# A change to a kernel

A Trainium2 kernel in raw Bass. Each change is traced through the code before it is run; then its result is given, and at the end why.

## The inputs

From the reference program:

~~~python
kernel_name = 'mk_macaron_d1_jaxref_r8_4f4652'
~~~

The reference program's inputs, by name, type and shape:

~~~text
L0_attn_x: float32 [4, 256, 256]
L0_attn_Wr: float32 [256, 256]
L0_attn_Wk: float32 [256, 256]
L0_attn_Wv: float32 [256, 256]
L0_attn_Wg: float32 [256, 256]
L0_attn_Wo: float32 [256, 256]
L0_attn_time_decay: float32 [16, 16]
L0_attn_time_first: float32 [16, 16]
L0_attn_tm_k: float32 [256]
L0_attn_tm_v: float32 [256]
L0_attn_tm_r: float32 [256]
L0_attn_tm_g: float32 [256]
L0_attn_ln_w: float32 [256]
L0_attn_ln_b: float32 [256]
L0_ffn_gate_weight: float32 [16, 256]
L0_ffn_e_score_correction_bias: float32 [16]
L0_ffn_gate_proj: float32 [16, 176, 256]
L0_ffn_up_proj: float32 [16, 176, 256]
L0_ffn_down_proj: float32 [16, 256, 176]
L0_ffn_shared_gate_w: float32 [352, 256]
L0_ffn_shared_up_w: float32 [352, 256]
L0_ffn_shared_down_w: float32 [256, 352]
~~~

## The kernel

This version passes the check below. Parts that the changes do not touch are left out, as marked.

~~~python
from contextlib import ExitStack
import concourse.bass as bass
import numpy as np
from concourse import mybir
F32 = mybir.dt.float32
F32R = mybir.dt.float32r
ALU = mybir.AluOpType
ACT = mybir.ActivationFunctionType
AX_X = mybir.AxisListType.X
P = 128
BATCH, SEQ, C = 4, 256, 256
TOKENS = BATCH * SEQ
HALVES = 2
N = TOKENS // HALVES
HB = BATCH // HALVES
K = C // P
HEADS, D = 16, 16
E, I, GROUPS, TOP_GROUPS, TOP_K, N_SHARED = 16, 176, 4, 2, 6, 2
ROUTE_SCALE = 2.5
EPS = 1e-5
SHARED_TILES = -(-I * N_SHARED // P)
EXPERT_TILES = E * I // P
TILES = SHARED_TILES + EXPERT_TILES
PASSES = 2 * HALVES
STEPS = PASSES * TILES
WCOLS = 2 * K * P + C
# ... lines 27 to 34 stand in the diff
C_PAR = C_RSTG + TT * GROUPS
# ... lines 36 to 50 stand in the diff
    with ctx:
        def sb(name, shape, dt=F32):
            return ctx.enter_context(nc.sbuf_tensor(name, shape, dt))
        def pb(name, shape):
            return ctx.enter_context(nc.psum_tensor(name, shape, F32))
# ... lines 56 to 70 stand in the diff
        eps = sb("eps", [P, 1])
        lam = sb("lam", [P, K])
        decay = sb("decay", [P, K])
        decay_t = sb("decay_t", [P, K, N])
# ... lines 75 to 81 left out
        w_hi = sb("w_hi", [P, WR, WCOLS], F32R)
        w_lo = sb("w_lo", [P, WR, WCOLS], F32R)
        hf = sb("hf", [P, K, N])
        h_hi = sb("h_hi", [P, 2, K, N], F32R)
        h_lo = sb("h_lo", [P, 2, K, N], F32R)
        sil = sb("sil", [P, BR, N])
        inter = sb("inter", [P, BR, N])
        in_hi = sb("in_hi", [P, BR, N], F32R)
# ... lines 90 to 96 stand in the diff
        pair = sb("pair", [P, 2, TT * GROUPS, 2])
        g4 = sb("g4", [P, 8, TT, GROUPS])
        g1 = sb("g1", [P, 8, TT])
        rt = sb("rt", [P, 5, TT, E])
# ... lines 101 to 103 left out
        ha = sb("ha", [P, K, N])
        xx = sb("xx", [P, K, N])
        xm = sb("xm", [P, 2, K, N])
        xm_hi = sb("xm_hi", [P, 2, K, N], F32R)
        xm_lo = sb("xm_lo", [P, 2, K, N], F32R)
        proj = {m: sb(f"{m}_t", [P, K, N]) for m in MIX}
        v_hi, v_lo = xm_hi[:, 0], xm_lo[:, 0]
# ... lines 111 to 116 stand in the diff
        G = pb("G", [P, N])
        U = pb("U", [P, N])
        CB = pb("CB", [P, N])
        O = pb("O", [P, N])
        A = [pb("A0", [P, N]), pb("A1", [P, N])]
        c_loaded, aw_loaded, sel_loaded = sem("c_loaded"), sem("aw_loaded"), sem("sel_loaded")
        x_loaded = [sem(f"x_loaded{half}") for half in range(HALVES)]
        w_loaded = [sem(f"w_loaded{i}") for i in range(RAW)]
        eps_set, lam_done, decay_done, dt_set, dt_done = (
# ... lines 126 to 133 stand in the diff
        sil_done, up_done, scaled_done = sem("sil_done"), sem("up_done"), sem("scaled_done")
        in_hi_done, in_lo_done, ffn_added = sem("in_hi_done"), sem("in_lo_done"), sem("ffn_added")
        logits_done, tanh_done, route_step, comb_done, comb_tr, comb_t_done = (
            sem(n) for n in ("logits_done", "tanh_done", "route_step", "comb_done", "comb_tr", "comb_t_done"))
        xx_done, xm_done, xm_hi_done, xm_lo_done, proj_mm, proj_out = (
# ... lines 139 to 146 stand in the diff
        block = ctx.enter_context(nc.Block())
        def half_x(half):
            return x[:, :, half * N:(half + 1) * N]
        def over_k(ap):
            return ap.unsqueeze(1).broadcast_to([P, K, N])
        def experts_before(s):
# ... lines 153 to 163 stand in the diff
            for s in range(STEPS):
                if s >= RAW:
                    sp.wait_ge(w_lo_done, s - RAW + 1)
                sp.dma_start(w_raw[:, s % RAW, :], w_d[s % TILES]).then_inc(w_loaded[s % RAW], 16)
# ... lines 168 to 176 left out
        def _(pool):
# ... lines 178 to 185 left out
            def split_w(s):
                pool.wait_ge(w_loaded[s % RAW], 16 * (s // RAW + 1))
                pool.wait_ge(w_hi_done, s + 1)
                if s >= WR:
# ... lines 190 to 204 stand in the diff
            act.wait_ge(c_loaded, 16)
            td = cst[:, C_PAR:C_PAR + K]
            nc.scalar.activation(lam[:], td, ACT.Exp).then_inc(lam_done, 1)
# ... lines 208 to 222 stand in the diff
                    act.wait_ge(u_done, (p - 1) * TILES)
                nc.scalar.copy(h_hi[:, p % 2], hf[:]).then_inc(h_hi_done, 1)
            def route(p):
                act.wait_ge(logits_done, p + 1)
                if p:
                    act.wait_ge(comb_done, p)
                nc.scalar.activation(score[:], A[0][:, 0:TT * E].rearrange("p (t e) -> p t e", t=TT),
                                     ACT.Tanh, scale=0.5).then_inc(tanh_done, 1)
            def route_out(p):
                act.wait_ge(comb_tr, p + 1)
                if p >= 2:
                    act.wait_ge(cb_done, (p - 1) * EXPERT_TILES)
                nc.scalar.copy(comb_t[:, p % 2], A[1][0:2 * E, :]).then_inc(comb_t_done, 1)
# ... lines 236 to 253 left out
            def mix_high(a, m):
                i = len(MIX) * a + m
                act.wait_ge(xm_done, 2 * (i + 1))
                if i >= 2:
                    act.wait_ge(proj_mm, K * (i - 1))
                if m < 2 and a:
                    act.wait_ge(vb_done, UNITS * a)
                    act.wait_ge(wo_mm, K * a)
                nc.scalar.copy(xm_hi[:, m % 2], xm[:, m % 2]).then_inc(xm_hi_done, 1)
            def project_out(a, m):
                for k in range(K):
                    i = K * (len(MIX) * a + m) + k
                    act.wait_ge(proj_mm, i + 1)
                    if a:
                        act.wait_ge(o_gated, K)
                    func = ACT.Tanh if MIX[m] == "g" else ACT.Copy
                    nc.scalar.activation(proj[MIX[m]][:, k, :], A[k][:], func,
                                         scale=0.5 if MIX[m] == "g" else 1.0).then_inc(proj_out, 1)
# ... lines 272 to 279 stand in the diff
                    act.wait_ge(wo_mm, K * a + k + 1)
# ... lines 281 to 329 stand in the diff
            def link(ins):
# ... lines 331 to 360 stand in the diff
                nc.vector.tensor_tensor(h_lo[:, p % 2], hf[:], h_hi[:, p % 2].bitcast(F32),
                                        ALU.subtract).then_inc(h_lo_done, 1)
            def top(values, thr, k, resets, out, t1, t2, cnt):
# ... lines 364 to 368 left out
                link(nc.vector.tensor_reduce(cnt, out, AX_X, ALU.add))
                link(nc.vector.tensor_scalar(cnt, cnt, -1.0, float(k), ALU.mult, ALU.add))
                link(nc.vector.tensor_tensor_scan(t2.rearrange(flat), resets, t1.rearrange(flat), 0.0,
                                                  ALU.mult, ALU.add))
# ... lines 373 to 380 stand in the diff
                by_two = choice[:].rearrange("p t (g a b) -> p (t g) a b", g=GROUPS, b=2)
                link(nc.vector.tensor_tensor(pair[:, 0], by_two[:, :, :, 0], by_two[:, :, :, 1], ALU.max))
# ... lines 383 to 391 left out
                hi1, lo1, hi2, lo2, thr, cnt = (g1[:, i] for i in range(6))
# ... lines 393 to 396 left out
                link(nc.vector.tensor_tensor(lo1, lo1, lo2, ALU.max))
# ... lines 398 to 403 stand in the diff
                                             choice[:].rearrange("p t (g i) -> p (t g) i", g=GROUPS),
                                             in_group, ALU.mult))
                for tt in range(TT):
# ... lines 407 to 413 stand in the diff
                link(nc.vector.reciprocal(g1[:, 6], cnt))
                link(nc.vector.tensor_tensor(rt[:, 3], rt[:, 4],
                                             g1[:, 6].unsqueeze(2).broadcast_to([P, TT, E]), ALU.mult))
                link(nc.vector.tensor_scalar(rt[:, 4], rt[:, 3], ROUTE_SCALE, None, ALU.mult))
# ... lines 418 to 438 left out
            def shift(a):
# ... lines 440 to 442 left out
                nc.vector.tensor_tensor(x4[:, :, 1:SEQ], h4[:, :, 0:SEQ - 1], h4[:, :, 1:SEQ],
                                        ALU.subtract).then_inc(xx_done, 1)
                nc.vector.tensor_tensor(x4[:, :, 0:1], h4[:, :, 1:2], h4[:, :, 0:1],
                                        ALU.subtract).then_inc(xx_done, 1)
            def mix(a, m):
# ... lines 448 to 453 stand in the diff
                    dve.wait_ge(og_lo_done, a)
                for k in range(K):
# ... lines 456 to 465 stand in the diff
                                        ALU.add).then_inc(gate_sig, 1)
                for k in range(K):
# ... lines 468 to 478 stand in the diff
                                            ALU.mult).then_inc(diag_v, 1)
            def add_diag(a, k):
                i = K * a + k
                dve.wait_ge(red_done, UNITS * a + D * (k + 1))
                dve.wait_ge(diag_v, i + 1)
                nc.vector.tensor_tensor(ysb[:, k, :], O[:], ha[:, k, :], ALU.add).then_inc(o_added, 1)
                dve.wait_ge(o_added, i + 1)
# ... lines 486 to 513 stand in the diff
                                            ALU.mult, ALU.add).then_inc(z_step, 1)
                dve.wait_ge(z_step, K * (a + 1))
                for k in range(K):
                    xk = x[:, k, a * N:(a + 1) * N]
                    nc.vector.tensor_tensor(xk, xk, ha[:, k, :], ALU.add).then_inc(att_added, 1)
            dve.wait_ge(c_loaded, 16)
            dve.wait_ge(decay_done, 1)
            dve.wait_ge(dt_set, 2)
# ... lines 522 to 533 stand in the diff
                    if t == AT_SPLIT:
# ... lines 535 to 577 stand in the diff
            def three(out, w_h, w_l, m_h, m_l, first, last):
# ... lines 579 to 588 stand in the diff
                mm.then_inc(ln_var, 1)
            def logits(p):
                pe.wait_ge(ln_h, NORM[f"f{p}"] + 1)
                for tt in range(TT):
                    for k in range(K):
                        mm = nc.tensor.matmul(A[0][:, tt * E:(tt + 1) * E], hf[:, k, tt * P:(tt + 1) * P],
# ... lines 595 to 620 stand in the diff
                    return
                if t == SHARED_TILES:
                    pe.wait_ge(comb_t_done, p + 1)
# ... lines 624 to 627 left out
            def down(s):
# ... lines 629 to 633 left out
                for c in range(K):
                    at = 2 * K * P + c * P
                    mm = three(Y[:, c, :], w_hi[:, s % WR, at:at + P], w_lo[:, s % WR, at:at + P],
                               in_hi[:, s % BR, :], in_lo[:, s % BR, :], t == 0, t == TILES - 1)
                mm.then_inc(down_done, 1)
            def project(a, m):
                i = len(MIX) * a + m
                pe.wait_ge(xm_hi_done, i + 1)
                pe.wait_ge(xm_lo_done, i + 1)
                for c in range(K):
                    if m:
                        pe.wait_ge(proj_out, K * (i - 1) + c + 1)
                    for k in range(K):
                        cols = slice(c * P, (c + 1) * P)
                        mm = three(A[c][:], aw_hi[:, m, k, cols], aw_lo[:, m, k, cols],
                                   xm_hi[:, m % 2, k, :], xm_lo[:, m % 2, k, :], k == 0, k == K - 1)
                    mm.then_inc(proj_mm, 1)
            def diag(a):
                pe.wait_ge(ruk_done, K * (a + 1))
                for k in range(K):
                    pe.wait_ge(proj_out, K * len(MIX) * (a + 1))
                    nc.tensor.matmul(A[k][:], head_ones, xx[:, k, :], start=True, stop=True).then_inc(diag_mm, 1)
            def spread_v(a, n):
                i = UNITS * a + n
# ... lines 658 to 676 stand in the diff
                pe.wait_ge(kv_done, UNITS * (a + 1))
                for c in range(K):
                    for k in range(K):
                        cols = slice(c * P, (c + 1) * P)
                        mm = three(A[c][:], aw_hi[:, 4, k, cols], aw_lo[:, 4, k, cols],
                                   og_hi[:, k, :], og_lo[:, k, :], k == 0, k == K - 1)
# ... lines 683 to 754 stand in the diff
    exp = (np.arange(2 * E) % E)[:, None] == unit_expert[None, :]
    return c, sel, exp.astype(np.float32).reshape(2 * E, EXPERT_TILES, P)
# ... lines 757 to 769 left out
    c, sel, exp = constants()
# ... lines 771 to 785 left out
~~~

## The check

Each version is built for the chip and then run in the instruction-level simulator with its race detector on. The run must end, and the outputs must be finite and agree with the reference within bounds. A version can fail by a data race, a semaphore race, a deadlock, NaN or inf, wrong values, a read of memory that it has not written, or a refusal by the build. The simulator fills memory that was never written with NaN and refuses most reads of bytes that still belong to an earlier tile. The race detector takes semaphore waits and drains, with what follows from them, as order. Queue order serves between TensorE's matmuls and transposes, except in the row-tile case below; on another engine it does not order a compute instruction's write after an earlier compute instruction's read, whatever the distance. It also counts as data races, when nothing orders them, two engines on one PSUM bank and 32-partition quadrant, reads included; two matmuls from different row tiles of one tiling mode into one bank and quadrant; and two Pool instructions in which different Q7 cores both read or both write the same 16 partitions, the cores being counted from each operand's start partition. A wait on an engine's compute instruction covers its earlier compute instructions. Most reads of SBUF or PSUM bytes last written under another tensor's name are refused, padding included.

## Change 1, to the kernel above

~~~diff
--- before.py
+++ after.py
@@ -27,8 +27,7 @@
 TT = N // P
 UNITS = K * D
 RAW, WR, BR, PR = 3, 3, 2, 3
-C_ONES, C_HEAD, C_IDENT, C_RED = 0, P, 2 * P, 3 * P
-C_GATE = C_RED + D * P
+C_ONES, C_HEAD, C_IDENT, C_GATE = 0, P, 2 * P, 3 * P
 C_BIAS = C_GATE + K * E
 C_RSTE = C_BIAS + E
 C_RSTG = C_RSTE + TT * E
@@ -36,15 +35,20 @@
 PARAMS = ("time_decay", "time_first", "tm_v", "tm_k", "tm_r", "tm_g", "ln_w", "ln_b")
 C_END = C_PAR + K * len(PARAMS)
 MIX = ("v", "k", "r", "g")
-AT_SPLIT = 6
-AT_LN_NEXT, AT_ROUTE_NEXT = 12, 13
-AT_ATT_LN, AT_PROJ = 1, 2
-AT_UNITS, UNITS_PER_STEP = 6, 3
-AT_POST = AT_UNITS + -(-(UNITS + 2) // UNITS_PER_STEP)
-AT_OUT_LN = AT_POST + 1
-AT_FFN_LN = AT_OUT_LN + 1
-AT_ROUTE = AT_FFN_LN + 1
-assert AT_ROUTE < TILES
+AT_SPLIT, AT_NORM_B = 5, 8
+AT_NORM_A, AT_MIX, AT_PREP, AT_UNITS = 1, 3, 6, 7
+SLOTS_PER_STEP, SCAN_LAG, READ_LAG, SUM_LAG = 3, 1, 2, 4
+SLOTS = UNITS + SUM_LAG
+AT_OUT = AT_UNITS + -(-SLOTS // SLOTS_PER_STEP)
+AT_NORM_O, AT_NORM_F = AT_OUT + 1, AT_OUT + 3
+assert AT_NORM_F + 2 < TILES
+def route_part(s, part):
+    for p, first in ((1, AT_NORM_B + 2), (2, TILES + AT_NORM_F + 2), (3, 2 * TILES + AT_NORM_F + 2)):
+        if s == first + part:
+            return p
+    if s == part:
+        return 0
+    return None
 NORM = {"f0": 0, "f1": 1, "a0": 2, "o0": 3, "f2": 4, "a1": 5, "o1": 6, "f3": 7}
 def macaron(nc, x_d, w_d, aw_d, c_d, sel_d, exp_d, out_d):
     ctx = ExitStack()
@@ -56,15 +60,13 @@
         def sem(name):
             return ctx.enter_context(nc.semaphore(name))
         cst = sb("cst", [P, C_END])
-        sel_j = sb("sel_j", [P, D, P], F32R)
+        sel_j = sb("sel_j", [P, 2, D, P], F32R)
         sel_e = sb("sel_e", [2 * E, EXPERT_TILES, P], F32R)
         ones_c = cst[:, C_ONES:C_ONES + P]
         head_ones = cst[:, C_HEAD:C_HEAD + P]
         ident = cst[:, C_IDENT:C_IDENT + P]
         gate_t = cst[:, C_GATE:C_GATE + K * E].rearrange("p (k e) -> p k e", k=K)
         bias = cst[:, C_BIAS:C_BIAS + E]
-        def red_j(j):
-            return cst[:, C_RED + j * P:C_RED + (j + 1) * P]
         def par(name, k):
             at = C_PAR + K * PARAMS.index(name) + k
             return cst[:, at:at + 1]
@@ -90,7 +92,9 @@
         in_lo = sb("in_lo", [P, BR, N], F32R)
         xc = sb("xc", [P, K, N])
         sq = sb("sq", [P, K, N])
-        sd = sb("sd", [P, N])
+        var_t = sb("var_t", [P, N // 32, 32])
+        sd = sb("sd", [P, N // 32])
+        rsd = sb("rsd", [P, N // 32])
         rstd = sb("rstd", [P, N])
         score = sb("score", [P, TT, E])
         choice = sb("choice", [P, TT, E])
@@ -111,6 +115,7 @@
         kv = early[:, 0:2 * N].rearrange("p (r t) -> p r t", r=2)
         state = sb("state", [P, 2, N + 1])
         rs = early[:, 2 * N:].rearrange("p (r t) -> p r t", r=PR)
+        rs_hi, rs_lo = xm_hi[:, 1], xm_lo[:, 1]
         og, og_hi, og_lo = xm[:, 1], xm_hi[:, 1], xm_lo[:, 1]
         ysb = xm[:, 0]
         Y = pb("Y", [P, K, N])
@@ -126,8 +131,9 @@
             sem("eps_set"), sem("lam_done"), sem("decay_done"), sem("dt_set"), sem("dt_done"))
         state0_set = sem("state0_set")
         aw_hi_done, aw_lo_done = sem("aw_hi_done"), sem("aw_lo_done")
-        ln_mean, ln_xc, ln_sq, ln_var, ln_sd, ln_rstd, ln_h = (
-            sem(n) for n in ("ln_mean", "ln_xc", "ln_sq", "ln_var", "ln_sd", "ln_rstd", "ln_h"))
+        ln_mean, ln_xc, ln_sq, ln_var, ln_turned, ln_sd, ln_rsd, ln_rstd, ln_h = (
+            sem(n) for n in ("ln_mean", "ln_xc", "ln_sq", "ln_var", "ln_turned", "ln_sd", "ln_rsd",
+                             "ln_rstd", "ln_h"))
         h_hi_done, h_lo_done = sem("h_hi_done"), sem("h_lo_done")
         w_hi_done, w_lo_done = sem("w_hi_done"), sem("w_lo_done")
         g_done, u_done, cb_done, down_done = sem("g_done"), sem("u_done"), sem("cb_done"), sem("down_done")
@@ -139,8 +145,9 @@
             sem(n) for n in ("xx_done", "xm_done", "xm_hi_done", "xm_lo_done", "proj_mm", "proj_out"))
         gate_sig, ruk_done, r_masked, v_hi_done, v_lo_done, diag_mm, diag_v = (
             sem(n) for n in ("gate_sig", "ruk_done", "r_masked", "v_hi_done", "v_lo_done", "diag_mm", "diag_v"))
-        vb_done, kv_done, scan_done, rs_done, red_done, o_added, o_gated = (
-            sem(n) for n in ("vb_done", "kv_done", "scan_done", "rs_done", "red_done", "o_added", "o_gated"))
+        vb_done, kv_done, scan_done, rs_done, rs_hi_done, rs_lo_done, red_done, o_added, o_gated = (
+            sem(n) for n in ("vb_done", "kv_done", "scan_done", "rs_done", "rs_hi_done", "rs_lo_done",
+                             "red_done", "o_added", "o_gated"))
         og_hi_done, og_lo_done, wo_mm, y_out, z_step, att_added = (
             sem(n) for n in ("og_hi_done", "og_lo_done", "wo_mm", "y_out", "z_step", "att_added"))
         out_stored = sem("out_stored")
@@ -153,11 +160,11 @@
             return s // TILES * EXPERT_TILES + max(0, s % TILES - SHARED_TILES)
         def is_expert(s):
             return s % TILES >= SHARED_TILES
-        def units_of(p, t):
-            if p not in (1, 2) or not AT_UNITS <= t < AT_POST:
-                return range(0)
-            first = (t - AT_UNITS) * UNITS_PER_STEP
-            return range(first, min(first + UNITS_PER_STEP, UNITS + 2))
+        def slots_of(p, t):
+            if p not in (1, 2) or not AT_UNITS <= t < AT_OUT:
+                return ()
+            first = (t - AT_UNITS) * SLOTS_PER_STEP
+            return tuple(n for n in range(first, first + SLOTS_PER_STEP) if n < SLOTS)
         @block.sync
         def _(sp):
             sp.dma_start(half_x(0), x_d[:, :, 0:N]).then_inc(x_loaded[0], 16)
@@ -190,15 +197,57 @@
                     pool.wait_ge(down_done, s - WR + 1)
                 nc.gpsimd.tensor_tensor(w_lo[:, s % WR, :], w_raw[:, s % RAW, :],
                                         w_hi[:, s % WR, :].bitcast(F32), ALU.subtract).then_inc(w_lo_done, 1)
+            def mix_low(a, m):
+                i = len(MIX) * a + m
+                pool.wait_ge(xm_done, 2 * (i + 1))
+                pool.wait_ge(xm_hi_done, i + 1)
+                if i >= 2:
+                    pool.wait_ge(proj_mm, K * (i - 1))
+                if m < 2 and a:
+                    pool.wait_ge(vb_done, UNITS * a)
+                    pool.wait_ge(wo_mm, K * a)
+                nc.gpsimd.tensor_tensor(xm_lo[:, m % 2], xm[:, m % 2], xm_hi[:, m % 2].bitcast(F32),
+                                        ALU.subtract).then_inc(xm_lo_done, 1)
+            def v_low(a):
+                pool.wait_ge(v_hi_done, a + 1)
+                pool.wait_ge(proj_mm, K * len(MIX) * (a + 1))
+                nc.gpsimd.tensor_tensor(v_lo, proj["v"][:], v_hi.bitcast(F32), ALU.subtract).then_inc(v_lo_done, 1)
+            def slot(a, n):
+                n -= READ_LAG
+                if not 0 <= n < UNITS:
+                    return
+                i = UNITS * a + n
+                pool.wait_ge(rs_hi_done, i + 1)
+                if n >= 2:
+                    pool.wait_ge(red_done, i - 1)
+                nc.gpsimd.tensor_tensor(rs_lo[:, n % 2, :], rs[:, i % PR, :], rs_hi[:, n % 2, :].bitcast(F32),
+                                        ALU.subtract).then_inc(rs_lo_done, 1)
+            def og_low(a):
+                pool.wait_ge(og_hi_done, a + 1)
+                nc.gpsimd.tensor_tensor(og_lo, og, og_hi.bitcast(F32), ALU.subtract).then_inc(og_lo_done, 1)
             split_w(0)
             for s in range(STEPS):
-                if s + 1 < STEPS:
-                    split_w(s + 1)
+                p, t = divmod(s, TILES)
+                a, slots = p - 1, slots_of(p, t)
+                for n in slots[:1]:
+                    slot(a, n)
                 pool.wait_ge(in_hi_done, s + 1)
                 if s >= BR:
                     pool.wait_ge(down_done, s - BR + 1)
                 nc.gpsimd.tensor_tensor(in_lo[:, s % BR, :], inter[:, s % BR, :],
                                         in_hi[:, s % BR, :].bitcast(F32), ALU.subtract).then_inc(in_lo_done, 1)
+                if s + 1 < STEPS:
+                    split_w(s + 1)
+                for n in slots[1:]:
+                    slot(a, n)
+                if p in (1, 2):
+                    if AT_MIX <= t < AT_MIX + 2:
+                        for m in (2 * (t - AT_MIX), 2 * (t - AT_MIX) + 1):
+                            mix_low(a, m)
+                    if t == AT_PREP:
+                        v_low(a)
+                    if t == AT_OUT - 1:
+                        og_low(a)
         @block.scalar
         def _(act):
             act.dma_start(cst[:], c_d).then_inc(c_loaded, 16)
@@ -208,15 +257,16 @@
             act.wait_ge(lam_done, 1)
             nc.scalar.activation(decay[:], lam[:], ACT.Exp, scale=-1.0).then_inc(decay_done, 1)
             act.wait_ge(eps_set, 1)
-            def norm(n):
+            def norm_squares(n):
                 act.wait_ge(ln_xc, n + 1)
                 if n:
                     act.wait_ge(ln_var, n)
                 nc.scalar.activation(sq[:], xc[:], ACT.Square).then_inc(ln_sq, 1)
-                act.wait_ge(ln_var, n + 1)
+            def norm_root(n):
+                act.wait_ge(ln_turned, n + 1)
                 if n:
-                    act.wait_ge(ln_rstd, n)
-                nc.scalar.activation(sd[:], A[1][:], ACT.Sqrt, bias=eps[:, 0:1]).then_inc(ln_sd, 1)
+                    act.wait_ge(ln_rsd, n)
+                nc.scalar.activation(sd[:], var_t[:, :, 0], ACT.Sqrt, bias=eps[:, 0:1]).then_inc(ln_sd, 1)
             def h_high(p):
                 act.wait_ge(ln_h, NORM[f"f{p}"] + 1)
                 if p >= 2:
@@ -272,8 +322,18 @@
             def v_high(a):
                 act.wait_ge(proj_mm, K * len(MIX) * (a + 1))
                 nc.scalar.copy(v_hi, proj["v"][:]).then_inc(v_hi_done, 1)
+            def slot(a, n):
+                n -= READ_LAG
+                if not 0 <= n < UNITS:
+                    return
+                i = UNITS * a + n
+                act.wait_ge(rs_done, i + 1)
+                if n >= 2:
+                    act.wait_ge(red_done, i - 1)
+                nc.scalar.copy(rs_hi[:, n % 2, :], rs[:, i % PR, :]).then_inc(rs_hi_done, 1)
             def og_high(a):
                 act.wait_ge(o_gated, K * (a + 1))
+                act.wait_ge(red_done, UNITS * (a + 1))
                 nc.scalar.copy(og_hi, og).then_inc(og_hi_done, 1)
             def y_copy(a):
                 for k in range(K):
@@ -281,49 +341,61 @@
                     if a:
                         act.wait_ge(ln_xc, NORM["o0"] + 1)
                     nc.scalar.copy(ysb[:, k, :], A[k][:]).then_inc(y_out, 1)
-            norm(0)
+            norm_squares(0)
+            norm_root(0)
             h_high(0)
             w_high(0)
             route(0)
             for s in range(STEPS):
                 p, t = divmod(s, TILES)
+                a, slots = p - 1, slots_of(p, t)
                 if s + 1 < STEPS:
                     w_high(s + 1)
                 tile(s)
+                for n in slots[:1]:
+                    slot(a, n)
+                if (q := route_part(s, 3)) is not None:
+                    route_out(q)
                 tile_high(s)
-                if s == 0:
-                    route_out(0)
+                for n in slots[1:]:
+                    slot(a, n)
                 if p == 0:
                     if t == AT_SPLIT:
                         act.wait_ge(aw_loaded, 16)
                         nc.scalar.copy(aw_hi[:], aw_raw).then_inc(aw_hi_done, 1)
-                    if t == AT_LN_NEXT:
-                        norm(NORM["f1"])
+                    if t == AT_NORM_B:
+                        norm_squares(NORM["f1"])
+                    if t == AT_NORM_B + 1:
+                        norm_root(NORM["f1"])
                         h_high(1)
-                    if t == AT_ROUTE_NEXT:
-                        route(1)
-                        route_out(1)
                 if p in (1, 2):
-                    a = p - 1
-                    if t == AT_ATT_LN:
-                        norm(NORM[f"a{a}"])
-                    if AT_PROJ <= t < AT_PROJ + len(MIX):
-                        m = t - AT_PROJ
-                        mix_high(a, m)
-                        project_out(a, m)
-                        if m == len(MIX) - 1:
-                            v_high(a)
-                    if t == AT_POST:
+                    if t == AT_NORM_A:
+                        norm_squares(NORM[f"a{a}"])
+                    if t == AT_NORM_A + 1:
+                        norm_root(NORM[f"a{a}"])
+                    if AT_MIX <= t <= AT_MIX + 2:
+                        for m in (2 * (t - AT_MIX), 2 * (t - AT_MIX) + 1):
+                            if t > AT_MIX:
+                                project_out(a, m - 2)
+                            if t < AT_MIX + 2:
+                                mix_high(a, m)
+                    if t == AT_PREP:
+                        v_high(a)
+                    if t == AT_OUT - 1:
                         og_high(a)
+                    if t == AT_OUT:
                         y_copy(a)
-                    if t == AT_OUT_LN:
-                        norm(NORM[f"o{a}"])
-                    if t == AT_FFN_LN:
-                        norm(NORM[f"f{p + 1}"])
+                    if t == AT_NORM_O:
+                        norm_squares(NORM[f"o{a}"])
+                    if t == AT_NORM_O + 1:
+                        norm_root(NORM[f"o{a}"])
+                    if t == AT_NORM_F:
+                        norm_squares(NORM[f"f{p + 1}"])
+                    if t == AT_NORM_F + 1:
+                        norm_root(NORM[f"f{p + 1}"])
                         h_high(p + 1)
-                    if t == AT_ROUTE:
-                        route(p + 1)
-                        route_out(p + 1)
+                if s and (q := route_part(s, 0)) is not None:
+                    route(q)
         @block.vector
         def _(dve):
             steps = [0]
@@ -331,30 +403,41 @@
                 steps[0] += 1
                 ins.then_inc(route_step, 1)
                 dve.wait_ge(route_step, steps[0])
-            def norm(n, src, dst):
+            def norm_center(n, src):
                 dve.wait_ge(ln_mean, n + 1)
                 if n:
                     dve.wait_ge(ln_sq, n)
                     dve.wait_ge(ln_h, n)
                 nc.vector.tensor_tensor(xc[:], src, over_k(A[0][:]), ALU.subtract).then_inc(ln_xc, 1)
+            def norm_scale(n, dst):
+                dve.wait_ge(ln_var, n + 1)
+                if n:
+                    dve.wait_ge(ln_sd, n)
+                nc.vector.transpose(var_t[:].rearrange("p a b -> p (a b)"), A[1][:]).then_inc(ln_turned, 1)
                 dve.wait_ge(ln_sd, n + 1)
-                nc.vector.reciprocal(rstd[:], sd[:]).then_inc(ln_rstd, 1)
+                if n:
+                    dve.wait_ge(ln_rstd, n)
+                nc.vector.reciprocal(rsd[:], sd[:]).then_inc(ln_rsd, 1)
+                dve.wait_ge(ln_rsd, n + 1)
+                if n:
+                    dve.wait_ge(ln_h, n)
+                nc.vector.transpose(rstd[:].rearrange("p (a b) -> p a b", b=32),
+                                    rsd[:].unsqueeze(2).broadcast_to([P, N // 32, 32])).then_inc(ln_rstd, 1)
                 dve.wait_ge(ln_rstd, n + 1)
                 dve.wait_ge(ln_xc, n + 1)
-                dve.wait_ge(ln_sq, n + 1)
                 nc.vector.tensor_tensor(dst, xc[:], over_k(rstd[:]), ALU.mult).then_inc(ln_h, 1)
-            def ffn_norm(p):
+            def ffn_center(p):
+                if p < 2:
+                    dve.wait_ge(x_loaded[p], 16)
+                else:
+                    dve.wait_ge(att_added, K * (p - 1))
+                norm_center(NORM[f"f{p}"], half_x(p % HALVES))
+            def ffn_scale(p):
                 if p:
                     dve.wait_ge(logits_done, p)
                     dve.wait_ge(h_hi_done, p)
                     dve.wait_ge(h_lo_done, p)
-                if p == 0:
-                    dve.wait_ge(x_loaded[0], 16)
-                elif p == 1:
-                    dve.wait_ge(x_loaded[1], 16)
-                else:
-                    dve.wait_ge(att_added, K * (p - 1))
-                norm(NORM[f"f{p}"], half_x(p % HALVES), hf[:])
+                norm_scale(NORM[f"f{p}"], hf[:])
                 dve.wait_ge(h_hi_done, p + 1)
                 if p >= 2:
                     dve.wait_ge(u_done, (p - 1) * TILES)
@@ -373,8 +456,10 @@
                 link(nc.vector.tensor_tensor(t2, t2, cnt.unsqueeze(2).broadcast_to([P, TT, n]), ALU.is_le))
                 link(nc.vector.tensor_tensor(t1, t1, t2, ALU.mult))
                 link(nc.vector.tensor_tensor(out, out, t1, ALU.add))
-            def route(p):
+            def choose_groups(p):
                 dve.wait_ge(tanh_done, p + 1)
+                if p:
+                    dve.wait_ge(comb_done, p)
                 link(nc.vector.tensor_scalar(score[:], score[:], 0.5, 0.5, ALU.mult, ALU.add))
                 link(nc.vector.tensor_tensor(choice[:], score[:], bias.unsqueeze(1).broadcast_to([P, TT, E]),
                                              ALU.add))
@@ -398,6 +483,7 @@
                 link(nc.vector.tensor_tensor(hi1, hi1, hi2, ALU.min))
                 link(nc.vector.tensor_tensor(thr, hi1, lo1, ALU.max))
                 top(gs, thr, TOP_GROUPS, cst[:, C_RSTG:C_RSTG + TT * GROUPS], g4[:, 4], g4[:, 5], g4[:, 6], cnt)
+            def choose_experts(p):
                 in_group = g4[:, 4].rearrange("p t g -> p (t g)").unsqueeze(2).broadcast_to(
                     [P, TT * GROUPS, E // GROUPS])
                 link(nc.vector.tensor_tensor(rt[:, 0].rearrange("p t (g i) -> p (t g) i", g=GROUPS),
@@ -407,7 +493,9 @@
                     ins = nc.vector.max(out=top8[:, tt, :], in_=rt[:, 0, tt, :])
                     link(ins)
                 top(rt[:, 0], top8[:, :, TOP_K - 1], TOP_K, cst[:, C_RSTE:C_RSTE + TT * E],
-                    rt[:, 1], rt[:, 2], rt[:, 3], cnt)
+                    rt[:, 1], rt[:, 2], rt[:, 3], g1[:, 5])
+            def weigh_experts(p):
+                cnt = g1[:, 5]
                 link(nc.vector.tensor_tensor(rt[:, 4], rt[:, 1], score[:], ALU.mult))
                 link(nc.vector.tensor_reduce(cnt, rt[:, 4], AX_X, ALU.add))
                 link(nc.vector.tensor_scalar(cnt, cnt, 1e-20, None, ALU.add))
@@ -448,6 +536,7 @@
                 i = len(MIX) * a + m
                 dve.wait_ge(xx_done, 2 * (a + 1))
                 if i >= 2:
+                    dve.wait_ge(xm_hi_done, i - 1)
                     dve.wait_ge(xm_lo_done, i - 1)
                 if m == 1 and a:
                     dve.wait_ge(og_hi_done, a)
@@ -456,10 +545,6 @@
                     nc.vector.scalar_tensor_tensor(
                         out=xm[:, m % 2, k, :], in0=xx[:, k, :], scalar=par(f"tm_{MIX[m]}", k),
                         in1=ha[:, k, :], op0=ALU.mult, op1=ALU.add).then_inc(xm_done, 1)
-                dve.wait_ge(xm_hi_done, i + 1)
-                dve.wait_ge(xm_done, 2 * (i + 1))
-                nc.vector.tensor_tensor(xm_lo[:, m % 2], xm[:, m % 2], xm_hi[:, m % 2].bitcast(F32),
-                                        ALU.subtract).then_inc(xm_lo_done, 1)
             def before_units(a):
                 dve.wait_ge(proj_out, K * len(MIX) * (a + 1))
                 nc.vector.tensor_scalar(proj["g"][:], proj["g"][:], 0.5, 0.5, ALU.mult,
@@ -468,11 +553,10 @@
                     nc.vector.scalar_tensor_tensor(
                         out=xx[:, k, :], in0=proj["r"][:, k, :], scalar=par("time_first", k),
                         in1=proj["k"][:, k, :], op0=ALU.mult, op1=ALU.mult).then_inc(ruk_done, 1)
-                dve.wait_ge(v_hi_done, a + 1)
-                nc.vector.tensor_tensor(v_lo, proj["v"][:], v_hi.bitcast(F32), ALU.subtract).then_inc(v_lo_done, 1)
                 dve.wait_ge(ruk_done, K * (a + 1))
                 nc.vector.memset(proj["r"][:].rearrange("p k (b t) -> p (k b) t", t=SEQ)[:, :, 0:1],
                                  0.0).then_inc(r_masked, 1)
+            def own_value(a):
                 for k in range(K):
                     dve.wait_ge(diag_mm, K * a + k + 1)
                     nc.vector.tensor_tensor(ha[:, k, :], A[k][:], proj["v"][:, k, :],
@@ -486,28 +570,40 @@
                 dve.wait_ge(gate_sig, a + 1)
                 nc.vector.tensor_tensor(og[:, k, :], ysb[:, k, :], proj["g"][:, k, :],
                                         ALU.mult).then_inc(o_gated, 1)
-            def unit(a, n):
+            def read_state(a, n):
                 i = UNITS * a + n
-                k, j = divmod(n, D)
+                dve.wait_ge(scan_done, i + 1)
+                dve.wait_ge(r_masked, a + 1)
+                if i >= PR:
+                    dve.wait_ge(rs_hi_done, i - PR + 1)
+                    dve.wait_ge(rs_lo_done, i - PR + 1)
+                nc.vector.tensor_tensor(rs[:, i % PR, :], proj["r"][:, n // D, :], state[:, i % 2, 0:N],
+                                        ALU.mult).then_inc(rs_done, 1)
+            def scan(a, n):
+                i = UNITS * a + n
+                dve.wait_ge(kv_done, i + 1)
+                if i >= 2:
+                    dve.wait_ge(rs_done, i - 1)
+                nc.vector.tensor_tensor_scan(state[:, i % 2, 1:N + 1], decay_t[:, n // D, :], kv[:, i % 2, :],
+                                             0.0, ALU.mult, ALU.add).then_inc(scan_done, 1)
+            def outer(a, n):
+                i = UNITS * a + n
                 dve.wait_ge(vb_done, i + 1)
                 if i >= 2:
                     dve.wait_ge(scan_done, i - 1)
-                nc.vector.tensor_tensor(kv[:, i % 2, :], proj["k"][:, k, :], A[n % 2][:],
+                nc.vector.tensor_tensor(kv[:, i % 2, :], proj["k"][:, n // D, :], A[n % 2][:],
                                         ALU.mult).then_inc(kv_done, 1)
-                dve.wait_ge(kv_done, i + 1)
-                if i >= 2:
-                    dve.wait_ge(rs_done, i - 1)
-                nc.vector.tensor_tensor_scan(state[:, i % 2, 1:N + 1], decay_t[:, k, :], kv[:, i % 2, :],
-                                             0.0, ALU.mult, ALU.add).then_inc(scan_done, 1)
-                dve.wait_ge(scan_done, i + 1)
-                dve.wait_ge(r_masked, a + 1)
-                if i >= PR:
-                    dve.wait_ge(red_done, i - PR + 1)
-                nc.vector.tensor_tensor(rs[:, i % PR, :], proj["r"][:, k, :], state[:, i % 2, 0:N],
-                                        ALU.mult).then_inc(rs_done, 1)
-            def out_norm(a):
-                dve.wait_ge(y_out, K * (a + 1))
-                norm(NORM[f"o{a}"], ysb, xx[:])
+            def slot(a, n):
+                if 0 <= n - READ_LAG < UNITS:
+                    read_state(a, n - READ_LAG)
+                if 0 <= n - SCAN_LAG < UNITS:
+                    scan(a, n - SCAN_LAG)
+                if n < UNITS:
+                    outer(a, n)
+                if n == D - 1 + SUM_LAG:
+                    add_diag(a, 0)
+            def out_scale(a):
+                norm_scale(NORM[f"o{a}"], xx[:])
                 dve.wait_ge(ln_h, NORM[f"o{a}"] + 1)
                 for k in range(K):
                     nc.vector.tensor_scalar(ha[:, k, :], xx[:, k, :], par("ln_w", k), par("ln_b", k),
@@ -522,12 +618,16 @@
             for k in range(K):
                 nc.vector.tensor_scalar(decay_t[:, k, :], decay_t[:, k, :], decay[:, k:k + 1], None,
                                         ALU.mult).then_inc(dt_done, 1)
-            ffn_norm(0)
+            ffn_center(0)
+            ffn_scale(0)
             for s in range(STEPS):
                 p, t = divmod(s, TILES)
+                a, slots = p - 1, slots_of(p, t)
+                for n in slots[:1]:
+                    slot(a, n)
                 tile(s)
-                if s == 0:
-                    route(0)
+                for n in slots[1:]:
+                    slot(a, n)
                 if t == 0 and p:
                     add_ffn(p - 1)
                 if p == 0:
@@ -535,43 +635,44 @@
                         dve.wait_ge(aw_hi_done, 1)
                         nc.vector.tensor_tensor(aw_lo[:], aw_raw, aw_hi[:].bitcast(F32),
                                                 ALU.subtract).then_inc(aw_lo_done, 1)
-                    if t == AT_LN_NEXT:
-                        ffn_norm(1)
-                    if t == AT_ROUTE_NEXT:
-                        route(1)
+                    if t == AT_NORM_B:
+                        ffn_center(1)
+                    if t == AT_NORM_B + 1:
+                        ffn_scale(1)
                 if p in (1, 2):
-                    a = p - 1
-                    if t == AT_ATT_LN:
+                    if t == AT_NORM_A:
                         dve.wait_ge(ffn_added, a + 1)
+                        norm_center(NORM[f"a{a}"], half_x(a))
+                    if t == AT_NORM_A + 1:
                         if a:
-                            dve.wait_ge(z_step, K * a)
-                        norm(NORM[f"a{a}"], half_x(a), ha[:])
-                        if a:
-                            dve.wait_ge(z_step, K * a)
+                            dve.wait_ge(att_added, K * a)
+                        norm_scale(NORM[f"a{a}"], ha[:])
                         shift(a)
-                    if AT_PROJ <= t < AT_PROJ + len(MIX):
-                        mix(a, t - AT_PROJ)
-                    if t == AT_UNITS:
+                    if AT_MIX <= t < AT_MIX + 2:
+                        for m in (2 * (t - AT_MIX), 2 * (t - AT_MIX) + 1):
+                            mix(a, m)
+                    if t == AT_PREP - 1:
                         dve.wait_ge(dt_done, K)
                         dve.wait_ge(state0_set, 1)
+                        dve.wait_ge(aw_hi_done, 1)
+                        dve.wait_ge(aw_lo_done, 1)
                         before_units(a)
-                    for n in units_of(p, t):
-                        if n < UNITS:
-                            unit(a, n)
-                        if n == D + 1:
-                            add_diag(a, 0)
-                    if t == AT_POST:
+                    if t == AT_PREP:
+                        own_value(a)
+                    if t == AT_OUT - 1:
                         add_diag(a, 1)
-                        dve.wait_ge(og_hi_done, a + 1)
-                        dve.wait_ge(o_gated, K * (a + 1))
-                        nc.vector.tensor_tensor(og_lo, og, og_hi.bitcast(F32),
-                                                ALU.subtract).then_inc(og_lo_done, 1)
-                    if t == AT_OUT_LN:
-                        out_norm(a)
-                    if t == AT_FFN_LN:
-                        ffn_norm(p + 1)
-                    if t == AT_ROUTE:
-                        route(p + 1)
+                    if t == AT_NORM_O:
+                        dve.wait_ge(y_out, K * (a + 1))
+                        norm_center(NORM[f"o{a}"], ysb)
+                    if t == AT_NORM_O + 1:
+                        out_scale(a)
+                    if t == AT_NORM_F:
+                        ffn_center(p + 1)
+                    if t == AT_NORM_F + 1:
+                        ffn_scale(p + 1)
+                for part, work in enumerate((choose_groups, choose_experts, weigh_experts)):
+                    if (q := route_part(s, part)) is not None:
+                        work(q)
             add_ffn(PASSES - 1)
         @block.tensor
         def _(pe):
@@ -579,10 +680,11 @@
                 nc.tensor.matmul(out, w_h, m_h, start=first, stop=False)
                 nc.tensor.matmul(out, w_l, m_h, start=False, stop=False)
                 return nc.tensor.matmul(out, w_h, m_l, start=False, stop=last)
-            def norm(n, src):
+            def norm_mean(n, src):
                 for k in range(K):
                     mm = nc.tensor.matmul(A[0][:], ones_c, src[:, k, :], start=(k == 0), stop=(k == K - 1))
                 mm.then_inc(ln_mean, 1)
+            def norm_var(n):
                 pe.wait_ge(ln_sq, n + 1)
                 for k in range(K):
                     mm = nc.tensor.matmul(A[1][:], ones_c, sq[:, k, :], start=(k == 0), stop=(k == K - 1))
@@ -595,26 +697,26 @@
                                               gate_t[:, k, :], start=(k == 0), stop=(k == K - 1))
                 mm.then_inc(logits_done, 1)
             def turn_comb(p):
-                pe.wait_ge(ln_sd, NORM[f"f{p}"] + 1)
+                pe.wait_ge(ln_turned, NORM[f"f{p}"] + 1)
                 pe.wait_ge(comb_done, p + 1)
                 for tt in range(TT):
                     mm = nc.tensor.transpose(A[1][0:2 * E, tt * P:(tt + 1) * P],
                                              comb2[:, tt].rearrange("p h e -> p (h e)").bitcast(F32), ident)
                 mm.then_inc(comb_tr, 1)
-            def gate_up(s):
+            def gate_up(s, gu):
                 p = s // TILES
+                bank, done, free = ((G, g_done, sil_done), (U, u_done, up_done))[gu]
                 pe.wait_ge(w_lo_done, s + 1)
                 if s % TILES == 0:
                     pe.wait_ge(h_hi_done, p + 1)
                     pe.wait_ge(h_lo_done, p + 1)
-                for gu, (bank, done, free) in enumerate(((G, g_done, sil_done), (U, u_done, up_done))):
-                    if s:
-                        pe.wait_ge(free, s)
-                    for k in range(K):
-                        at = (gu * K + k) * P
-                        mm = three(bank[:], w_hi[:, s % WR, at:at + P], w_lo[:, s % WR, at:at + P],
-                                   h_hi[:, p % 2, k, :], h_lo[:, p % 2, k, :], k == 0, k == K - 1)
-                    mm.then_inc(done, 1)
+                if s:
+                    pe.wait_ge(free, s)
+                for k in range(K):
+                    at = (gu * K + k) * P
+                    mm = three(bank[:], w_hi[:, s % WR, at:at + P], w_lo[:, s % WR, at:at + P],
+                               h_hi[:, p % 2, k, :], h_lo[:, p % 2, k, :], k == 0, k == K - 1)
+                mm.then_inc(done, 1)
             def spread_comb(s):
                 p, t = divmod(s, TILES)
                 if t < SHARED_TILES:
@@ -658,19 +760,28 @@
                 k, j = divmod(n, D)
                 if n < 2:
                     pe.wait_ge(diag_v, K * (a + 1))
+                    pe.wait_ge(v_hi_done, a + 1)
+                    pe.wait_ge(v_lo_done, a + 1)
                 else:
                     pe.wait_ge(kv_done, i - 1)
-                nc.tensor.matmul(A[n % 2][:], sel_j[:, j, :], v_hi[:, k, :], start=True, stop=False)
-                nc.tensor.matmul(A[n % 2][:], sel_j[:, j, :], v_lo[:, k, :], start=False,
+                nc.tensor.matmul(A[n % 2][:], sel_j[:, 0, j, :], v_hi[:, k, :], start=True, stop=False)
+                nc.tensor.matmul(A[n % 2][:], sel_j[:, 0, j, :], v_lo[:, k, :], start=False,
                                  stop=True).then_inc(vb_done, 1)
-            def reduce(a, n):
+            def sum_rows(a, n):
                 i = UNITS * a + n
                 k, j = divmod(n, D)
-                pe.wait_ge(rs_done, i + 1)
+                pe.wait_ge(rs_hi_done, i + 1)
+                pe.wait_ge(rs_lo_done, i + 1)
                 if j == 0 and K * a + k:
                     pe.wait_ge(o_added, K * a + k)
-                nc.tensor.matmul(O[:], red_j(j), rs[:, i % PR, :], start=(j == 0),
+                nc.tensor.matmul(O[:], sel_j[:, 1, j, :], rs_hi[:, n % 2, :], start=(j == 0), stop=False)
+                nc.tensor.matmul(O[:], sel_j[:, 1, j, :], rs_lo[:, n % 2, :], start=False,
                                  stop=(j == D - 1)).then_inc(red_done, 1)
+            def slot(a, n):
+                if n < UNITS:
+                    spread_v(a, n)
+                if 0 <= n - SUM_LAG < UNITS:
+                    sum_rows(a, n - SUM_LAG)
             def out_project(a):
                 pe.wait_ge(og_hi_done, a + 1)
                 pe.wait_ge(og_lo_done, a + 1)
@@ -683,72 +794,78 @@
                     mm.then_inc(wo_mm, 1)
             pe.wait_ge(c_loaded, 16)
             pe.wait_ge(x_loaded[0], 16)
-            norm(0, half_x(0))
+            norm_mean(0, half_x(0))
+            norm_var(0)
             logits(0)
             pe.wait_ge(sel_loaded, 32)
             for s in range(STEPS + 1):
                 p, t = divmod(s, TILES)
+                a, slots = p - 1, slots_of(p, t)
                 if s < STEPS:
-                    gate_up(s)
-                    if s == 1:
-                        turn_comb(0)
+                    gate_up(s, 0)
+                    for n in slots[:1]:
+                        slot(a, n)
+                    gate_up(s, 1)
+                    if (q := route_part(s, 3)) is not None:
+                        turn_comb(q)
                     spread_comb(s)
+                for n in slots[1:2]:
+                    slot(a, n)
                 if s:
                     down(s - 1)
+                for n in slots[2:]:
+                    slot(a, n)
                 if s == STEPS:
                     break
                 if p == 0:
-                    if t == AT_LN_NEXT:
+                    if t == AT_NORM_B:
                         pe.wait_ge(x_loaded[1], 16)
                         pe.wait_ge(tanh_done, 1)
+                        norm_mean(NORM["f1"], half_x(1))
+                    if t == AT_NORM_B + 1:
                         pe.wait_ge(comb_t_done, 1)
-                        norm(NORM["f1"], half_x(1))
-                    if t == AT_ROUTE_NEXT:
-                        logits(1)
-                        turn_comb(1)
+                        norm_var(NORM["f1"])
                 if p in (1, 2):
-                    a = p - 1
-                    if t == AT_ATT_LN:
+                    if t == AT_NORM_A:
                         pe.wait_ge(ffn_added, a + 1)
-                        pe.wait_ge(tanh_done, p + a)
-                        pe.wait_ge(comb_t_done, p + a)
-                        norm(NORM[f"a{a}"], half_x(a))
-                    if AT_PROJ <= t < AT_PROJ + len(MIX):
-                        if t == AT_PROJ:
-                            pe.wait_ge(ln_sd, NORM[f"a{a}"] + 1)
+                        pe.wait_ge(tanh_done, p + 1)
+                        norm_mean(NORM[f"a{a}"], half_x(a))
+                    if t == AT_NORM_A + 1:
+                        pe.wait_ge(comb_t_done, p + 1)
+                        norm_var(NORM[f"a{a}"])
+                    if AT_MIX < t <= AT_MIX + 2:
+                        if t == AT_MIX + 1:
+                            pe.wait_ge(ln_turned, NORM[f"a{a}"] + 1)
                             pe.wait_ge(aw_lo_done, 1)
-                        project(a, t - AT_PROJ)
-                    if t == AT_UNITS:
+                        for m in (2 * (t - AT_MIX) - 2, 2 * (t - AT_MIX) - 1):
+                            project(a, m)
+                    if t == AT_PREP:
                         diag(a)
-                        pe.wait_ge(v_hi_done, a + 1)
-                        pe.wait_ge(v_lo_done, a + 1)
-                    for n in units_of(p, t):
-                        if n < UNITS:
-                            spread_v(a, n)
-                        if n >= 2:
-                            reduce(a, n - 2)
-                    if t == AT_POST:
+                    if t == AT_OUT:
                         out_project(a)
-                    if t == AT_OUT_LN:
+                    if t == AT_NORM_O:
                         pe.wait_ge(y_out, K * (a + 1))
-                        norm(NORM[f"o{a}"], ysb)
-                    if t == AT_FFN_LN:
-                        pe.wait_ge(ln_sd, NORM[f"o{a}"] + 1)
+                        norm_mean(NORM[f"o{a}"], ysb)
+                    if t == AT_NORM_O + 1:
+                        norm_var(NORM[f"o{a}"])
+                    if t == AT_NORM_F:
                         pe.wait_ge(att_added, K * (a + 1))
-                        norm(NORM[f"f{p + 1}"], half_x((p + 1) % HALVES))
-                    if t == AT_ROUTE:
-                        logits(p + 1)
-                        turn_comb(p + 1)
+                        norm_mean(NORM[f"f{p + 1}"], half_x((p + 1) % HALVES))
+                    if t == AT_NORM_F + 1:
+                        pe.wait_ge(ln_turned, NORM[f"o{a}"] + 1)
+                        norm_var(NORM[f"f{p + 1}"])
+                if s and (q := route_part(s, 0)) is not None:
+                    logits(q)
 def constants():
     c = np.zeros((P, C_END), np.float32)
     c[:, C_ONES:C_ONES + P] = 1.0 / C
     head = np.arange(P) // D
     c[:, C_HEAD:C_HEAD + P] = head[:, None] == head[None, :]
     c[:, C_IDENT:C_IDENT + P] = np.eye(P)
-    sel = np.zeros((P, D, P), np.float32)
+    sel = np.zeros((P, 2, D, P), np.float32)
     for j in range(D):
-        sel[:, j, :] = (head[:, None] == head[None, :]) & (np.arange(P) % D == j)[:, None]
-        c[:, C_RED + j * P:C_RED + (j + 1) * P] = sel[:, j, :].T
+        sel[:, 0, j, :] = (head[:, None] == head[None, :]) & (np.arange(P) % D == j)[:, None]
+        sel[:, 1, j, :] = sel[:, 0, j, :].T
     c[:, C_RSTE:C_RSTE + TT * E] = np.arange(TT * E) % E != 0
     c[:, C_RSTG:C_RSTG + TT * GROUPS] = np.arange(TT * GROUPS) % GROUPS != 0
     unit_expert = np.arange(E * I) // I
~~~

### Trace

1. The diff, in order.
- Constants: C_RED leaves `cst`; `sel_j` becomes [P, 2, D, P]. A new schedule of AT_* values, slots and `route_part`.
- Tiles: `var_t` [P,16,32], `sd` and `rsd` [P,16]. `rs_hi, rs_lo` alias `xm_hi[:, 1], xm_lo[:, 1]`, as do `og_hi, og_lo`.
- Semaphores: ln_turned, ln_rsd, rs_hi_done, rs_lo_done.
- Pool takes over `mix_low`, `v_low`, the rs_lo slot and `og_low`.
- ACT: norm is split in two; it gains rs_hi slots, a red_done wait in `og_high` and a new order.
- DVE: norm becomes center and scale with two transposes; route has three parts; units become a skewed pipeline.
- PE: norm is split, `gate_up` is called per bank, `sum_rows` uses two F32R matmuls, and turn_comb moves.

2. Numbers. SHARED_TILES = ceil(352/128) = 3, EXPERT_TILES = 22, TILES = 25. UNITS = 32, SLOTS = 36. AT_OUT = 7 + 12 = 19, AT_NORM_O = 20, AT_NORM_F = 22; 24 < 25 satisfies the assert. Route parts: p=0 at s=0..3, p=1 at 10..13, p=2 at 49..52, p=3 at 74..77.

3. Is the transposed norm the right arithmetic? A[1] holds the same variance row in all partitions. Blockwise, var_t[32q+i, 32b+j] = A[1][32q+j, 32b+i], the variance of token 32b+i. Column j=0 gives sd[32q+i, b]. The second transpose reads rsd broadcast over 32, so rstd[32q+i, 32b+j] = rsd[32q+j, b], token 32b+j. That is the wanted layout. The Vector page gives the 32×32 block transpose; the Trainium skill does not say whether a three-dimensional, step-0 input is accepted. Both operands have the same [P,16,32] shape with an innermost block of 32, so nothing printed contradicts it; some doubt stays.

4. Norm hazards. var_t is rewritten after `dve.wait_ge(ln_sd, n)`, sd after `ln_rsd` n, rsd after `ln_rstd` n, rstd after `ln_h` n. xc is rewritten after `ln_sq` n and `ln_h` n, which are its readers. sq waits `ln_var` n. RAW waits stand at ln_var, ln_turned, ln_sd, ln_rsd and ln_rstd, all n+1. The removed ln_sq wait in the last step protected no write of xc there.

5. A[0] and A[1] across phases. norm_mean(f1) at s=8 waits tanh_done 1; norm_var(f1) at s=9 waits comb_t_done 1. logits(1) at s=10 waits ln_h, behind DVE's read of A[0]. For p=2: logits(2) at s=49; norm_mean(a1) at s=51 waits tanh_done 3; turn_comb(2) at s=52 waits ln_turned 5, and f2 is norm 4; norm_var(a1), later in that step, waits comb_t_done 3. project(a,0) waits ln_turned; its A[0] is clear because xm_hi_done follows DVE's center. At the tail, norm_mean(o) waits y_out, f's mean waits att_added, f's var waits ln_turned of o. No bank is open to two engines.

6. Does route at s=3 lock up? DVE runs weigh_experts(0) at the end of s=2. PE at s=3 runs gate_up, turn_comb(0) waiting comb_done 1, then spread_comb(3) waiting comb_t_done 1. ACT runs tile(3), route_out(0), tile_high(3). This needs ACT's `tile` not to wait on CB; its body is left out. The new placement between it and `tile_high` is consistent with g_done there and scaled_done later. At s=52, t=2, route_out(2) precedes the first expert tile s=53 and waits cb_done 22, long met.

7. Projection phase, a=0. At t=3 DVE mixes m=0,1, and ACT and Pool split them. At t=4 PE projects 0,1; ACT does project_out(0), mix_high(2) waiting proj_mm 2, project_out(1), mix_high(3) waiting proj_mm 4. DVE's mix(2) needs xm_hi_done 1 and xm_lo_done 1, both from t=3. At t=5 PE projects 2,3 and ACT evacuates; before_units waits proj_out 8. No cycle. At a=1, Pool's `mix_low` waits vb_done 32 and wo_mm 2 before overwriting v_lo and og_lo. DVE's mix(1) waits og_hi_done and og_lo_done; mix(0) follows att_added, which covers both ysb readers.

8. Slots. Slot n on DVE: read_state(n-2), scan(n-1), outer(n).
- n=0: PE's spread_v waits diag_v 2 and the v splits. DVE only does outer(0).
- n=2: read_state(0) writes rs[0]; ACT makes rs_hi[0], Pool rs_lo[0]; PE sums at slot 4.
- rs reuse: read_state(3) waits rs_hi_done 1 and rs_lo_done 1, its only readers now.
- rs_hi[0] reuse by unit 2 waits red_done 1; Pool likewise.
- n=19, t=13: PE sum_rows(15), then DVE add_diag(0) waits red_done 16. sum_rows(16) at slot 20 waits o_added 1.
- n=35, t=18: sum_rows(31) gives red_done 32 for add_diag(1).

9. Could placement within the step cross? PE's first slot lies between G and U. DVE's first slot precedes tile(s), and gate_up(s,0) waits only sil_done(s) and w_lo_done s+1, which Pool supplies in step s-1. ACT's first slot comes after tile(s), which can use G already. Pool's first slot waits for that ACT slot, then in_hi. sum_rows(n-4) needs rs_lo from slot n-2, in step s-1 when n is first. Pool's split_w(s+1) asks down_done s-1, so down(s-2), issued at PE step s-1. All waits point backwards.

10. Question: rs_hi, og_hi and the m=1,3 operands share bytes. Unit 0's rs_hi follows rs_done, which descends from vb_done, diag and all of proj_mm, so project(3) and Pool's mix_low have finished. og_hi is closed by `act.wait_ge(red_done, UNITS * (a + 1))`; Pool's og_lo follows og_hi_done. At a=1 `act.wait_ge(wo_mm, K * a)` closes reuse. A Pool reader of proj["v"] is new: v_lo_done leads through spread_v to o_gated, which `project_out` waits for.

11. Early memory: kv and rs lie in `early`, whose definition is left out; new waits aw_hi_done and aw_lo_done stand before the units. F32R with F32R holds in sum_rows, and sel plane 1 is the transpose of plane 0. cst loses 8 KiB per partition, sel_j gains 8 KiB, and var_t takes what sd gave up. Pool touches no PSUM. choose_experts passes `g1[:, 5]`, the old cnt, and weigh_experts names it again.

12. No fault was found. The riskiest new access is the rs_hi/og_hi aliasing, closed by the red_done wait in `og_high`. The remaining doubt is the broadcast transpose and the unseen bodies of `tile`. The forecast is a pass.

Verdict before the run: it passes the check (chance of passing: 77 in 100).

### Result

The version passed the check.

## Why change 1 passed

A near version deadlocked:

~~~text
DeadlockException: Deadlock detected!
simulate(): machine quiescent with 34 timeline(s) still parked — deadlock:
  core 0 I-121: parked on SemWait { wait: SyncWait { sync_type: semaphore, id: 128, ant_name: Some("w_lo_done"), wait_mode: sem_ge_imm, wait_value: Some(32), wait_reg: None }, receive_overhead_ns: 0 }
  core 0 I-1507: parked on SemWait { wait: SyncWait { sync_type: semaphore, id: 149, ant_name: Some("proj_mm"), wait_mode: sem_ge_imm, wait_value: Some(4), wait_reg: None }, receive_overhead_ns: 8 }
[cut]
~~~

From that version to this one:

~~~diff
--- before.py
+++ after.py
@@ -374,10 +374,10 @@
                     if t == AT_NORM_A + 1:
                         norm_root(NORM[f"a{a}"])
-                    if AT_MIX <= t < AT_MIX + 2:
+                    if AT_MIX <= t <= AT_MIX + 2:
                         for m in (2 * (t - AT_MIX), 2 * (t - AT_MIX) + 1):
-                            mix_high(a, m)
-                    if AT_MIX < t <= AT_MIX + 2:
-                        for m in (2 * (t - AT_MIX) - 2, 2 * (t - AT_MIX) - 1):
-                            project_out(a, m)
+                            if t > AT_MIX:
+                                project_out(a, m - 2)
+                            if t < AT_MIX + 2:
+                                mix_high(a, m)
                     if t == AT_PREP:
                         v_high(a)
~~~

The easiest break is ACT's order at `AT_MIX + 1`, where two projections must be evacuated while two more inputs are split. For a=0, `mix_high(3)` overwrites `xm_hi[:, 1]` and so waits `proj_mm` for K*(3-1) = 4, the end of `project(0, 1)`. Before writing A[0] and A[1], that projection waits `pe.wait_ge(proj_out, K * (i - 1) + c + 1)`, that is 1 and 2, which only `project_out(0, 0)` posts.

This version calls `project_out(a, m - 2)` ahead of `mix_high(a, m)`, so `proj_out` reaches 2 before ACT asks for `proj_mm` 4.

The near version issued `mix_high` 2 and 3 before either `project_out`. `mix_high(2)` gets its 2; `mix_high(3)` waits for 4 while PE, held at 2, waits for an evacuation queued behind that wait. The message shows a wait parked on `proj_mm` 4, likely this one (`project_out(0, 1)` and Pool's `mix_low(0, 3)` ask for 4 too, but the first sits behind it and the second behind its own wait for `xm_hi_done` 4). The `w_lo_done` 32 wait is likely SP's load of s=34, a consequence.

The rule comes from the code: on one in-order stream, a wait must not precede the instruction whose increment its producer needs. The skill page gives each engine its own instruction stream. The cycle is in the semaphores themselves; the near version on a chip is not run.

The trace in hindsight. Step 7 decided it: it lists `project_out(0)`, `mix_high(2)`, `project_out(1)`, `mix_high(3)` with `proj_mm` 2 and 4, and closes "No cycle". It does not spell out PE's `proj_out` wait, which makes the order necessary.

Step 11 is false in "var_t takes what sd gave up": `sd` falls from 2048 to 64 bytes per partition, giving up 1984, while `var_t` takes 2048; with `rsd` the net growth is 128 bytes, which is harmless.

Step 6 rested on the left-out body of `tile`, and steps 3 and 12 left the broadcast transpose open. The result settles both for the build and simulator; it does not settle the transpose on a chip.

To carry over. When splitting and evacuating of several projections are batched into one step on one engine, check each buffer-reuse wait against the calls queued after it: if the awaited matmul needs a bank freed by one of those calls, the order deadlocks.
